# A change to a kernel

A Trainium2 kernel in Tile for eight cores. Each change is traced through the code before it is run; then its result is given, and at the end why.

## The inputs

From the reference program:

~~~python
kernel_name = 'mk_macaron_d1_jaxref_r4_bfa9d4'
~~~

The reference program's inputs, by name, type and shape, before any split over the cores:

~~~text
L0_attn_x: bfloat16 [8, 512, 256]
L0_attn_Wk: bfloat16 [256, 256]
L0_attn_Wq: bfloat16 [256, 256]
L0_attn_Wv: bfloat16 [256, 256]
L0_attn_Wo: bfloat16 [256, 256]
L0_attn_bo: bfloat16 [256]
L0_ffn_gate_w: bfloat16 [8, 256]
L0_ffn_shared_gate: bfloat16 [512, 256]
L0_ffn_shared_up: bfloat16 [512, 256]
L0_ffn_shared_down: bfloat16 [256, 512]
L0_ffn_r_gate: bfloat16 [8, 512, 256]
L0_ffn_r_up: bfloat16 [8, 512, 256]
L0_ffn_r_down: bfloat16 [8, 256, 512]
~~~

## The kernel

This version passes the check below.

~~~python
import concourse.bass as bass
import concourse.tile as tile
from concourse import mybir
from concourse.replica_groups import CoreAddress, get_dma_mask_from_physical, logical_to_physical_core_id
BF = mybir.dt.bfloat16
F16 = mybir.dt.float16
F32 = mybir.dt.float32
ALU = mybir.AluOpType
ACTF = mybir.ActivationFunctionType
AX = mybir.AxisListType
ALL = ("core_a", "core_b", "hbm")
def input_shard_spec():
    return {
        "L0_attn_x": (ALL, None, None),
        "L0_ffn_r_gate": (ALL, None, None),
        "L0_ffn_r_up": (ALL, None, None),
        "L0_ffn_r_down": (ALL, None, None),
    }
def A(t):
    return t[tuple(slice(None) for _ in t.shape)]
def bc(ap, dim, n):
    shape = list(ap.shape)
    shape[dim] = n
    return ap.broadcast_to(shape)
class K:
    def __init__(self, tc, ins, outs):
        self.tc, self.nc, self.ins, self.outs = tc, tc.nc, ins, outs
    def ps(self, shape, dt=F32, tag="ps"):
        self.n += 1
        return self.psum.tile(shape, dt, name=f"{tag}{self.n}", tag=tag, bufs={"ps": 6, "pv": 2}[tag])
    def sb(self, shape, dt, name, tag=None):
        return self.sbuf.tile(shape, dt, name=name, tag=tag or name)
    def consts(self):
        nc = self.nc
        sb = self.sb
        import numpy as np
        import ml_dtypes
        p = np.arange(128)
        cols = {}
        cols["idb"] = np.eye(128)
        cols["U"] = (p[:, None] < p[None, :]).astype(float)
        cols["ist"] = (p[:, None] % 64 == np.arange(64)[None]).astype(float)
        ist = cols.pop("ist")
        cols["i325"] = np.tile(3.25 * ist, (1, 4))
        cols["i7"] = np.tile(7.0 * ist, (1, 4))
        row = np.arange(128) % 32
        ind = np.zeros((128, 128))
        ind[row == 0, :64] = -1.0
        ind[row == 1, 64:] = -1.0
        cols["ind"] = ind
        cols["pool16"] = (p[:, None] // 8 == np.arange(16)[None]) * 0.125
        half = (p[:, None] // 64 == np.arange(2)[None]).astype(float)
        cols["bones"] = np.repeat(half, 64, axis=1)
        cols["b32"] = np.repeat(half, 16, axis=1)
        def table(cols, npdt, dt, nm, eng):
            data = np.concatenate(list(cols.values()), axis=1).astype(npdt)
            t = sb([data.shape[0], data.shape[1]], dt, nm)
            eng.dma_start(out=t[:], in_=A(nc.inline_tensor(data, name="tab_" + nm)))
            o = 0
            for k, v in cols.items():
                setattr(self, k, t[:, o:o + v.shape[1]])
                o += v.shape[1]
        table({"idb": cols.pop("idb")}, ml_dtypes.bfloat16, BF, "cid", nc.sync)
        def later():
            fc = {}
            fc["sid"] = p[:, None] + 128.0 * np.arange(8)[None]
            fc["rev8"] = np.tile(8.0 - np.arange(8)[None], (128, 4))
            fc["mask2"] = (p[:, None] % 32 // 16 == np.arange(2)[None]).astype(float)
            fc["hm"] = half
            table(fc, np.float32, F32, "cf32", nc.sync)
            self.rev8 = self.rev8.rearrange("p (a b) -> p a b", a=4)
            table(cols, ml_dtypes.bfloat16, BF, "cbf", nc.sync)
            for k in ("i325", "i7"):
                setattr(self, k, getattr(self, k).rearrange("p (a b) -> p a b", a=4))
            self.bones = self.bones.rearrange("p (a b) -> p a b", a=2)
            self.b32 = self.b32.rearrange("p (a b) -> p a b", a=2)
            hc = {"idh": np.eye(128), "iotas": np.tile(np.arange(1024.0)[None], (128, 1))}
            table(hc, np.float16, F16, "cf16", nc.sync)
        self.eps = sb([128, 1], F32, "eps")
        nc.vector.memset(self.eps[:], 1e-5)
        self.mhalf = sb([128, 4], F32, "mhalf")
        nc.vector.memset(self.mhalf[:], -0.5)
        self.ones = sb([128, 128], BF, "ones")
        nc.vector.memset(self.ones[:], 1.0)
        self.nones = sb([128, 128], BF, "nones")
        nc.vector.memset(self.nones[:], -1.0)
        self.onesh = sb([128, 128], F16, "onesh")
        nc.vector.memset(self.onesh[:], 1.0)
        return later
    def copy(self, eng, out, in_):
        if eng == "a":
            self.last_copy = {"a": self.nc.scalar.copy(out, in_)}
        else:
            self.nc.vector.tensor_copy(out, in_)
    def wpiece(self, pieces, out, nat, tag="ps"):
        nc = self.nc
        for i0 in range(0, len(pieces), 4):
            part = pieces[i0:i0 + 4]
            n = len(part) * 128
            pt = self.ps([128, n], BF, tag)
            for i, (m, a, j) in enumerate(part):
                nc.tensor.transpose(pt[:, i * 128:(i + 1) * 128], nat[m][:, a, j * 128:(j + 1) * 128], self.idb[:])
            self.copy("da"[i0 // 4 % 2], out[:, i0 * 128:i0 * 128 + n], pt[:])
    def layernorm(self, x, nm, engs, groups, pool=False):
        nc = self.nc
        st = self.sb([128, 4, 6], F32, nm + "st")
        mv = self.sb([128, 4, 2], F32, nm + "mv")
        rs = self.sb([128, 4], F32, nm + "rs")
        ln = self.sb([128, 4], F32, nm + "ln")
        nmr = self.sb([128, 4], F32, nm + "nmr")
        hi = self.sb([128, 4, 256], BF, nm + "hi")
        for k in groups:
            for c in k:
                nc.vector.bn_stats(st[:, c, :], x[c])
            for c in k:
                nc.vector.bn_aggr(mv[:, c, :], st[:, c, :])
            r = slice(k[0], k[-1] + 1)
            if pool:
                nc.vector.tensor_scalar(ln[:, r], mv[:, r, 1], 1e-5, None, ALU.add)
                last = nc.gpsimd.tensor_tensor(rs[:, r], ln[:, r], self.mhalf[:, r], ALU.pow)
            else:
                nc.scalar.activation(ln[:, r], mv[:, r, 1], ACTF.Ln, bias=self.eps[:])
                last = nc.scalar.activation(rs[:, r], ln[:, r], ACTF.Exp, scale=-0.5)
            if any(engs[c] == "a" for c in k):
                nc.vector.scalar_tensor_tensor(nmr[:, r], mv[:, r, 0], -1.0, rs[:, r], ALU.mult, ALU.mult)
            for c in k:
                if engs[c] == "a":
                    nc.scalar.activation(hi[:, c, :], x[c], ACTF.Identity, scale=rs[:, c:c + 1], bias=nmr[:, c:c + 1])
                else:
                    nc.vector.tensor_scalar(hi[:, c, :], x[c], mv[:, c, 0:1], rs[:, c:c + 1], ALU.subtract, ALU.mult)
        return hi, rs, last
    def split(self, src, nm, shape, tags=(None, None)):
        hi, lo = self.sb(shape, BF, nm + "_h", tag=tags[0]), self.sb(shape, BF, nm + "_l", tag=tags[1])
        self.nc.vector.tensor_copy(A(hi), src)
        self.nc.vector.tensor_tensor(A(lo), src, A(hi), ALU.subtract)
        return hi, lo
    def gate_weights(self, gw):
        nc, sb = self.nc, self.sb
        sm = sb([8, 1], F32, "gsm")
        nc.vector.reduce_sum(sm[:], gw[:], AX.X)
        nc.vector.tensor_scalar(sm[:], sm[:], 1.0 / 256, None, ALU.mult)
        gc = sb([8, 256], F32, "gc")
        nc.vector.tensor_scalar(gc[:], gw[:], sm[:], None, ALU.subtract)
        parts = self.split(gc[:], "gc", [8, 256])
        gp = self.ps([128, 2, 2, 8], BF)
        self.gwT = sb([128, 2, 2, 8], BF, "gwT")
        for k in range(2):
            for h in range(2):
                nc.tensor.transpose(gp[:, k, h, :], parts[k][:, h * 128:(h + 1) * 128], self.idb[0:8, 0:8])
        nc.vector.tensor_copy(self.gwT[:], gp[:])
    def logits1(self, xT):
        lg = self.ps([128, 4, 8], tag="pv")
        for c in range(4):
            for k in range(4):
                self.nc.tensor.matmul(lg[:, c, :], xT[:, k % 2, c * 128:(c + 1) * 128], self.gwT[:, k // 2, k % 2, :], start=(k == 0), stop=(k == 3))
        return lg
    def wo_gate(self):
        nc, sb = self.nc, self.sb
        tp = self.ps([128, 2, 256], BF, "pv")
        for h in range(2):
            for d in range(2):
                nc.tensor.transpose(tp[:, h, d * 128:(d + 1) * 128], self.wo[:, d, h * 128:(h + 1) * 128], self.idb[:])
        woT = sb([128, 2, 256], BF, "woT")
        nc.scalar.copy(woT[:], tp[:])
        bp = self.ps([128, 2, 2], BF, "pv")
        for h in range(2):
            nc.tensor.transpose(bp[:, h, 0:1], self.bo[0:1, h * 128:(h + 1) * 128], self.idb[0:1, 0:1])
        boT = sb([128, 2], BF, "boT")
        nc.vector.tensor_copy(boT[:], bp[:, :, 0])
        gp = self.ps([128, 2, 8], tag="pv")
        for d in range(2):
            for k in range(4):
                nc.tensor.matmul(gp[:, d, :], woT[:, k % 2, d * 128:(d + 1) * 128], self.gwT[:, k // 2, k % 2, :], start=(k == 0), stop=(k == 3))
        self.wog = self.split(gp[:], "wog", [128, 2, 8])
        gb = self.ps([1, 8], tag="pv")
        for k in range(4):
            nc.tensor.matmul(gb[:], boT[:, k % 2:k % 2 + 1], self.gwT[:, k // 2, k % 2, :], start=(k == 0), stop=(k == 3))
        self.bog = self.split(gb[:], "bog", [1, 8])
    def logits_x1(self):
        nc = self.nc
        lg = self.ps([128, 4, 8])
        for c in range(4):
            t = slice(c * 128, (c + 1) * 128)
            terms = [(self.x1T[i][:, h, t], self.gwT[:, k, h, :]) for i, k in ((0, 0), (0, 1), (1, 0)) for h in range(2)]
            terms += [(self.ones[0:1, :], b[:]) for b in self.bog]
            for i, (l, r) in enumerate(terms):
                nc.tensor.matmul(lg[:, c, :], l, r, start=(i == 0), stop=(i == len(terms) - 1))
        self.lgx1 = self.sb([128, 4, 8], F32, "lgx1")
        nc.vector.tensor_copy(self.lgx1[:], lg[:])
    def logits2(self, oT):
        lg = self.ps([128, 4, 8], tag="pv")
        nc = self.nc
        for c in range(4):
            t = slice(c * 128, (c + 1) * 128)
            terms = [(oT[:, d, t], w[:, d, :]) for w in self.wog for d in (1, 0)]
            for i, (l, r) in enumerate(terms):
                nc.tensor.matmul(lg[:, c, :], l, r, start=(i == 0), stop=(i == len(terms) - 1))
        out = self.sb([128, 4, 8], F32, "lg2")
        nc.vector.tensor_add(out[:], lg[:], self.lgx1[:])
        return out
    def warm(self, n):
        w = self.ps([128, 512], tag="pv")
        for i in range(n):
            self.nc.tensor.matmul(w[:], self.wall[0][:, 0, 0:128], self.wall[0][:, 0, 0:512], start=True, stop=True)
    def xtrans(self, xn, out, engs):
        nc = self.nc
        for h in range(2):
            pt = self.ps([128, 512], BF)
            for c in range(4):
                nc.tensor.transpose(pt[:, c * 128:(c + 1) * 128], xn[:, c, h * 128:(h + 1) * 128], self.idb[:])
            self.copy(engs[h], out[:, h, :], pt[:])
    def wg(self, W, h, f):
        return W[0][:, h * 512 + f * 128:h * 512 + (f + 1) * 128]
    def wu(self, W, h, f):
        if f < 3:
            return W[0][:, 1024 + h * 384 + f * 128:1024 + h * 384 + (f + 1) * 128]
        return W[1][:, h * 128:(h + 1) * 128]
    def wd(self, W, f):
        return W[1][:, 256 + f * 256:256 + (f + 1) * 256]
    def ffn(self, x, xs, nm, two_phase, logits, engs):
        nc, tc = self.nc, self.tc
        sb, ps = self.sb, self.ps
        PE = mybir.EngineType.PE
        with tc.manual_schedule(engines={PE}):
            if not two_phase:
                for c in range(4):
                    self.copy("a", x[:, c, :], xs[c])
            with tc.high_priority():
                if two_phase:
                    hi, rs, ex = self.layernorm(xs, "f", engs, [(0, 1, 2, 3)])
                    with tc.issue_after(self.evac.ins):
                        self.silu_table = nc.scalar.preload_act_table_set("silu_and_others")
                else:
                    hi, rs, _ = self.layernorm(xs, "f", engs, [(0, 1, 2, 3)], pool=True)
                pre = self.silu_table
            lg = logits()
            with tc.high_priority():
                mx = sb([128, 4], F32, "mx")
                nc.vector.reduce_max(mx[:], lg[:], AX.X)
                eq = sb([128, 4, 8], F32, "eq")
                nc.vector.tensor_tensor(eq[:], lg[:], bc(mx[:].unsqueeze(2), 2, 8), ALU.is_ge)
                nc.vector.tensor_mul(eq[:], eq[:], self.rev8[:])
                mc = sb([128, 4], F32, "mc")
                nc.vector.reduce_max(mc[:], eq[:], AX.X)
                oh = sb([128, 4, 8], BF, "oh")
                nc.vector.tensor_tensor(oh[:], eq[:], bc(mc[:].unsqueeze(2), 2, 8), ALU.is_equal)
                sc = sb([128, 4], F32, "sc")
                nc.vector.tensor_tensor(sc[:], mx[:], rs[:], ALU.mult)
                with tc.issue_after(pre.ins):
                    nc.scalar.activation(sc[:], sc[:], ACTF.Tanh, scale=0.5)
                nc.vector.tensor_scalar(sc[:], sc[:], 0.5, 0.5, ALU.mult, ALU.add)
            if not two_phase:
                self.warm(16)
            hT = sb([128, 2, 512], BF, "fhT")
            with tc.high_priority():
                self.xtrans(hi, hT, "ad")
            if two_phase:
                self.shared_weights(0)
            def shared_gu(f):
                g_, u_ = ps([128, 512]), ps([128, 512])
                for h in range(2):
                    nc.tensor.matmul(g_[:], self.wg(self.shw, h, f), hT[:, h, :], start=(h == 0), stop=(h == 1))
                for h in range(2):
                    nc.tensor.matmul(u_[:], self.wu(self.shw, h, f), hT[:, h, :], start=(h == 0), stop=(h == 1))
                return g_, u_
            sh = sb([128, 4, 512], BF, "sh")
            def shared_act(f, gu):
                sg = self.sbuf2.tile([128, 512], BF, name=f"ssg{f}{nm}", tag="ssg")
                with tc.issue_after(pre.ins):
                    nc.scalar.activation(sg[:], gu[0][:], ACTF.Silu)
                with tc.issue_after(placed.ins):
                    nc.vector.scalar_tensor_tensor(sh[:, f, :], gu[1][:], 0.5, sg[:], ALU.mult, ALU.mult)
            with tc.high_priority():
                rk = ps([128, 4, 8])
                for c in range(4):
                    nc.tensor.matmul(rk[:, c, :], self.U[:], oh[:, c, :], start=True, stop=(c == 0))
                    for c2 in range(c):
                        nc.tensor.matmul(rk[:, c, :], self.ones[:], oh[:, c2, :], start=False, stop=(c2 == c - 1))
                t = sb([128, 4, 8], F32, "rkt")
                nc.vector.tensor_mul(t[:], rk[:], oh[:])
                rank = sb([128, 4], F32, "rank")
                nc.vector.reduce_sum(rank[:], t[:], AX.X)
                slot = sb([128, 4], F32, "slot")
                nc.vector.tensor_scalar(slot[:], mc[:], -128.0, 1024.0, ALU.mult, ALU.add)
                nc.vector.tensor_add(slot[:], slot[:], rank[:])
                ov = sb([128, 4], F32, "ov")
                nc.vector.tensor_scalar(ov[:], rank[:], 128.0, None, ALU.is_ge)
                nc.vector.scalar_tensor_tensor(slot[:], ov[:], 4096.0, slot[:], ALU.mult, ALU.add)
                P = sb([128, 4, 1024], BF, "P", tag="big1")
                for c in range(4):
                    placed = nc.vector.tensor_scalar(P[:, c, :], self.iotas[:], slot[:, c:c + 1], sc[:, c:c + 1], ALU.is_equal, ALU.mult)
            for f in range(4):
                if f == 2 and two_phase:
                    self.shared_weights(1)
                shared_act(f, shared_gu(f))
            PT = sb([128, 8, 512], BF, "PT", tag="big2")
            xsT = sb([128, 2, 1024], BF, "xsT")
            for hf in range(2):
                for h in range(2):
                    pp = ps([128, 512])
                    for c in range(4):
                        nc.tensor.matmul(pp[:], hi[:, c, h * 128:(h + 1) * 128], P[:, c, hf * 512:(hf + 1) * 512], start=(c == 0), stop=(c == 3))
                    self.copy("da"[h], xsT[:, h, hf * 512:(hf + 1) * 512], pp[:])
            dg = sb([128, 4, 128], F16, "dg")
            for c in range(4):
                nc.vector.tensor_scalar(dg[:, c, :], self.idh[:], slot[:, c:c + 1], None, ALU.mult)
            ovs = sb([128, 1], F32, "ovs")
            nc.vector.reduce_sum(ovs[:], ov[:], AX.X)
            ovb = sb([128, 1], BF, "ovb")
            nc.vector.tensor_copy(ovb[:], ovs[:])
            srow_p = ps([128, 512])
            for c in range(4):
                nc.tensor.matmul(srow_p[:, c * 128:(c + 1) * 128], self.onesh[:], dg[:, c, :], start=True, stop=True)
            srow = sb([128, 512], F16, "srow")
            nc.scalar.copy(srow[:], srow_p[:])
            ovp = ps([1, 1])
            nc.tensor.matmul(ovp[:], ovb[:], self.ones[:, 0:1], start=True, stop=True)
            ovi = sb([1, 1], mybir.dt.int32, "ovi")
            nc.vector.tensor_copy(ovi[:], ovp[:])
            ye = sb([128, 8, 256], BF, "ye")
            he = sb([128, 8, 512], BF, "he")
            sg = sb([128, 8, 512], BF, "sg")
            def W(e):
                return (self.wall[0][:, e, :], self.wall[1][:, e, :])
            def gu(p_, base, fn, e, fs):
                for i, f in enumerate(fs):
                    for h in range(2):
                        nc.tensor.matmul(p_[:, i * 128:(i + 1) * 128], fn(W(e), h, f), xsT[:, h, e * 128:(e + 1) * 128], start=(h == 0), stop=(h == 1))
            def silu(e, g_):
                with tc.issue_after(pre.ins):
                    nc.scalar.activation(sg[:, e, :], g_[:], ACTF.Silu)
            last = [None]
            def down(e):
                y_ = ps([128, 256])
                for f in range(4):
                    nc.tensor.matmul(y_[:], he[:, e, f * 128:(f + 1) * 128], self.wd(W(e), f), start=(f == 0), stop=(f == 3))
                last[0] = nc.scalar.copy(ye[:, e, :], y_[:])
                nc.vector.tensor_scalar(PT[:, e, :], srow[:], self.sid[:, e:e + 1], 0.5, ALU.is_equal, ALU.mult)
            if two_phase:
                for e in range(8):
                    g_ = ps([128, 512])
                    gu(g_, 0, self.wg, e, range(4))
                    silu(e, g_)
                    u_ = ps([128, 384])
                    gu(u_, 0, self.wu, e, range(3))
                    nc.vector.tensor_mul(he[:, e, :384], u_[:], sg[:, e, :384])
                for e in range(9):
                    if e < 8:
                        u_ = ps([128, 128])
                        gu(u_, 0, self.wu, e, range(3, 4))
                        nc.vector.tensor_mul(he[:, e, 384:], u_[:], sg[:, e, 384:])
                    if e:
                        down(e - 1)
            else:
                for e in range(9):
                    if e < 8:
                        g_ = ps([128, 512])
                        gu(g_, 0, self.wg, e, range(4))
                        silu(e, g_)
                        u_ = ps([128, 512])
                        gu(u_, 0, self.wu, e, range(4))
                        nc.vector.tensor_mul(he[:, e, :], u_[:], sg[:, e, :])
                    if e:
                        down(e - 1)
            if two_phase:
                with tc.issue_after(last[0].ins):
                    nc.scalar.preload_act_table_set("natural_log_exp_and_others")
            self.overflow(ovi, ov, oh, sc, hi, x, pre, nm, two_phase)
            fin = [ps([128, 256])[:] for c in range(4)]
            for c in range(4):
                y_ = fin[c]
                for f in range(4):
                    nc.tensor.matmul(y_, sh[:, f, c * 128:(c + 1) * 128], self.wd(self.shw, f), start=(f == 0), stop=False)
                for e in range(8):
                    nc.tensor.matmul(y_, PT[:, e, c * 128:(c + 1) * 128], ye[:, e, :], start=False, stop=(e == 7 and not two_phase))
                if two_phase:
                    nc.tensor.matmul(y_, self.idb[:], x[:, c, :], start=False, stop=True)
                else:
                    nc.vector.tensor_add(self.xo[:, c, :], y_, x[:, c, :])
        return fin
    def overflow(self, ovi, ov, oh, sc, hi, x, pre, nm, restore):
        nc, tc = self.nc, self.tc
        sb, ps = self.sb, self.ps
        cnt = nc.values_load(ovi[0:1, 0:1], min_val=0, max_val=512)
        with tc.If(cnt > 0), tc.manual_schedule(engines={mybir.EngineType.Activation}):
            nc.scalar.preload_act_table_set("silu_and_others")
            xs = sb([128, 4, 256], BF, "ovxs")
            for c in range(4):
                nc.vector.tensor_scalar(xs[:, c, :], hi[:, c, :], sc[:, c:c + 1], None, ALU.mult)
            xT = sb([128, 2, 512], BF, "ovxT")
            self.xtrans(xs, xT, "da")
            m = sb([128, 4, 8], F32, "ovm")
            nc.vector.tensor_tensor(m[:], oh[:], bc(ov[:].unsqueeze(2), 2, 8), ALU.mult)
            nc.vector.tensor_scalar(m[:], m[:], 0.5, None, ALU.mult)
            with tc.For_i(0, 8) as e:
                W = [w[:, bass.ds(e, 1), :].rearrange("p a f -> p (a f)") for w in self.wall]
                me = sb([128, 4, 1], F32, "ovme")
                nc.vector.tensor_copy(me[:], m[:, :, bass.ds(e, 1)])
                h_ = sb([128, 4, 512], BF, "ovh", tag="xsT")
                for f in range(4):
                    g_, u_ = ps([128, 512]), ps([128, 512])
                    for h in range(2):
                        nc.tensor.matmul(g_[:], self.wg(W, h, f), xT[:, h, :], start=(h == 0), stop=(h == 1))
                    for h in range(2):
                        nc.tensor.matmul(u_[:], self.wu(W, h, f), xT[:, h, :], start=(h == 0), stop=(h == 1))
                    s_ = sb([128, 512], BF, "ovs_")
                    nc.scalar.activation(s_[:], g_[:], ACTF.Silu)
                    nc.vector.tensor_mul(h_[:, f, :], u_[:], s_[:])
                for c in range(4):
                    y_ = ps([128, 256])
                    for f in range(4):
                        nc.tensor.matmul(y_[:], h_[:, f, c * 128:(c + 1) * 128], self.wd(W, f), start=(f == 0), stop=(f == 3))
                    nc.vector.scalar_tensor_tensor(x[:, c, :], y_[:], me[:, c, :], x[:, c, :], ALU.mult, ALU.add)
            if restore:
                nc.scalar.preload_act_table_set("natural_log_exp_and_others")
    def attn(self, x1p):
        nc, tc = self.nc, self.tc
        sb, ps = self.sb, self.ps
        with tc.high_priority():
            xn, _, _ = self.layernorm(x1p, "a", "dada", [(0,), (1,), (2,), (3,)])
        with tc.manual_schedule(engines={mybir.EngineType.PE}):
            return self.attn_body(x1p, xn)
    def attn_body(self, x1p, xn):
        nc, tc = self.nc, self.tc
        sb, ps = self.sb, self.ps
        F = self.filler(x1p, xn)
        def warm(n):
            for i in range(n):
                nc.tensor.matmul(wbank[:], self.wall[0][:, 0, 0:128], self.wall[0][:, 0, 0:512], start=True, stop=True)
        wbank = ps([128, 512])
        self.wo_gate()
        warm(8)
        with tc.high_priority():
            xlp = ps([128, 2, 64], tag="pv")
            for h in range(2):
                for c in range(4):
                    nc.tensor.matmul(xlp[:, h, c * 16:(c + 1) * 16], xn[:, c, h * 128:(h + 1) * 128], self.pool16[:], start=True, stop=True)
            xlT = sb([128, 2, 64], BF, "xlT")
            nc.vector.tensor_copy(xlT[:], xlp[:])
        F["xnT"](0)
        warm(1)
        with tc.high_priority():
            qlp = ps([128, 2, 64], tag="pv")
            klp = ps([128, 2, 64], tag="pv")
            for dst, w in ((qlp, self.wq), (klp, self.wk)):
                for d in range(2):
                    for h in range(2):
                        nc.tensor.matmul(dst[:, d, :], w[:, h, d * 128:(d + 1) * 128], xlT[:, h, :], start=(h == 0), stop=(h == 1))
            QL = sb([128, 2, 2, 64], BF, "QL")
            KL = sb([128, 2, 2, 64], BF, "KL")
            for par in range(2):
                nc.vector.tensor_scalar(QL[:, :, par, :], qlp[:], self.mask2[:, par:par + 1], 0.25, ALU.mult, ALU.mult)
            klT = sb([128, 2, 64], BF, "klT")
            nc.scalar.copy(klT[:], klp[:])
        self.QL, self.KL, self.klT = QL, KL, klT
        F["xnT"](1)
        warm(2)
        with tc.high_priority():
            X, XT, XX, cc = [], [], [], []
            l2 = [ps([128, 2, 64], tag="pv" if g % 2 else "ps") for g in range(4)]
            for d in range(2):
                for g in range(4):
                    r = slice(32 * g, 32 * g + 32)
                    nc.tensor.matmul(l2[g][:, d, :], QL[r, d], klT[r, d, :], start=True, stop=True)
        F["KL"]()
        F["kT"](0)
        F["kT"](1)
        F["qT"](0)
        F["qT"](1)
        warm(2)
        with tc.high_priority():
            m2 = [sb([128, 4], F32, f"m2{G}") for G in range(2)]
            e2 = [sb([128, 4, 64], F32, f"e2{G}") for G in range(2)]
            r2 = [sb([128, 4], F32, f"r2{G}") for G in range(2)]
            for G in range(2):
                for gl in range(2):
                    nc.vector.reduce_max(m2[G][:, 2 * gl:2 * gl + 2], l2[2 * G + gl][:], AX.X, negate=True)
            for i in range(4):
                nc.scalar.activation(e2[0][:, i, :], l2[i // 2][:, i % 2, :], ACTF.Exp, bias=m2[0][:, i:i + 1], accum_out=r2[0][:, i:i + 1])
            for gl in range(2):
                i = slice(2 * gl, 2 * gl + 2)
                nc.vector.tensor_tensor(e2[1][:, i, :], l2[2 + gl][:], bc(m2[1][:, i].unsqueeze(2), 2, 64), ALU.add)
            nc.scalar.activation(e2[1][:], e2[1][:], ACTF.Exp)
            for G in range(2):
                if G:
                    nc.vector.reduce_sum(r2[1][:], e2[1][:], AX.X)
                nc.vector.reciprocal(r2[G][:], r2[G][:])
                XX.append(sb([128, 8, 64], BF, f"X{G}"))
                X.append(XX[G][:, 4:8])
                nc.vector.tensor_tensor(X[G], e2[G][:], bc(r2[G][:].unsqueeze(2), 2, 64), ALU.mult)
        def transposed(G):
            with tc.high_priority():
                xt = ps([128, 4, 64], BF, tag="pv")
                for i in range(4):
                    for par in range(2):
                        r = slice(par * 64, par * 64 + 64)
                        nc.tensor.transpose(xt[r, i, :], X[G][r, i, :], self.idb[r, r])
                XT.append(XX[G][:, 0:4])
                nc.scalar.copy(XT[G], xt[:])
                cs = ps([128, 4, 64], tag="pv")
                nc.tensor.matmul(cs[:], self.bones[:], X[G], start=True, stop=True)
                cm = sb([128, 4], F32, f"cm{G}")
                nc.vector.reduce_max(cm[:], cs[:], AX.X)
                nc.vector.reciprocal(cm[:], cm[:])
                cc.append(bc(cm[:].unsqueeze(2), 2, 64))
        def mm(out, l, rr):
            for i in range(4):
                for par in range(2):
                    r = slice(par * 64, par * 64 + 64)
                    m = nc.tensor.matmul(out[r, i, :], l[r, i, :], rr[r, i, :], start=True, stop=True)
            return m
        zy = XX
        self.queue = {"d": [], "a": []}
        def steps(G):
            if G:
                yield
                yield
            for it in range(6):
                def tl(nm, n=1, dt=BF):
                    return self.sbuf2.tile([128, n * 4, 64], dt, name=f"{nm}{G}_{it}", tag=f"{nm}{G}")
                last = it == 5
                Am, B, H, A2, D, new = tl("A"), tl("B"), tl("H", 1, F32), tl("A2"), tl("D"), tl("zy", 2)
                z, y = zy[G][:, 0:4], zy[G][:, 4:8]
                with tc.high_priority():
                    a = ps([128, 4, 64], tag="pv")
                    mm(a, XT[G], z)
                    if it == 0:
                        nc.vector.tensor_tensor(Am[:], a[:], cc[G], ALU.mult)
                    else:
                        nc.scalar.copy(Am[:], a[:])
                    nc.vector.tensor_tensor(B[:], Am[:], self.i7, ALU.subtract)
                    nc.vector.scalar_tensor_tensor(H[:], Am[:], -3.75, self.i325, ALU.mult, ALU.add)
                yield
                with tc.high_priority():
                    b = ps([128, 4, 64], tag="pv")
                    mm(b, Am, Am)
                    nc.scalar.copy(A2[:], b[:])
                yield
                with tc.high_priority():
                    q = ps([128, 4, 64], tag="pv")
                    mm(q, A2, B)
                    nc.vector.scalar_tensor_tensor(D[:], q[:], -0.25, H[:], ALU.mult, ALU.add)
                yield
                with tc.high_priority():
                    c = ps([128, 8, 64], tag="pv")
                    if not last:
                        mm(c[:, 0:4], y, D)
                    mm(c[:, 4:8], D, y)
                    for k in ((1,) if last else (0, 1)):
                        k = slice(4 * k, 4 * k + 4)
                        if it == 0:
                            nc.vector.tensor_tensor(new[:, k], c[:, k], cc[G], ALU.mult)
                        else:
                            nc.scalar.copy(new[:, k], c[:, k])
                    zy[G] = new
                yield
        run = [steps(G) for G in range(2)]
        transposed(0)
        F["v"](0)
        transposed(1)
        F["v"](2)
        F["warm"] = warm
        gaps = {
            0: [("s3max", 0)], 2: [("x1t", 1, 0)], 4: [("x1t", 1, 1)], 6: [("x1t", 0, 0)], 8: [("x1t", 0, 1)],
            10: [("m3T", 0)], 11: [("s3max", 1)], 13: [("e3", 0, 0)], 16: [("e3", 0, 1)],
            21: [("m3T", 1)], 22: [("s1max", 0)], 24: [("e3", 1, 0)], 27: [("e3", 1, 1)],
            31: [("W", 0)], 32: [("m1T", 0)], 33: [("s1max", 1)], 35: [("e1", 0, 0)], 37: [("e1", 0, 1)],
            39: [("W", 1)], 41: [("den", 0)], 43: [("m1T", 1)], 44: [("e1", 1, 0)], 46: [("e1", 1, 1)], 47: [("lg",)],
        }
        ET = mybir.EngineType
        with tc.manual_schedule(engines={ET.DVE, ET.Activation}):
            for i in range(52):
                if next(run[i % 2], 0) == 0:
                    continue
                for piece in gaps.get(i, [("warm", 1)] if i < 20 else ()):
                    F[piece[0]](*piece[1:])
                if i % 8 in (2, 3, 6, 7):
                    self.pop("d")
                if i % 8 in (1, 4, 5, 7):
                    self.pop("a")
            F["den"](1)
            self.pop("d", 99)
            self.pop("a", 99)
        T = self.T
        x1h, x1l = T["x1"]
        xp = [ps([128, 256], tag="ps") for c in range(4)]
        def opened(c):
            for i, (l, r_) in enumerate(((self.idb, x1h[:, c, :]), (self.idb, x1l[:, c, :]), (self.ones, self.bo[:]))):
                nc.tensor.matmul(xp[c][:], l[:], r_, start=(i == 0), stop=False)
        opened(0)
        with tc.high_priority():
            Mb = self.Mb
            mp = ps([128, 8, 16], tag="pv")
            for G in range(2):
                for i in range(4):
                    p = 4 * (i % 2) + 2 * G + i // 2
                    for par in range(2):
                        r = slice(par * 64, par * 64 + 64)
                        nc.tensor.matmul(mp[r, p, :], zy[G][r, 4 + i, :], T["W"][r, p, :], start=True, stop=True)
            opened(1)
            opened(2)
            for par in range(2):
                nc.vector.tensor_copy(Mb[64 * par:64 * par + 64, :, par, :], mp[64 * par:64 * par + 64])
            oT = sb([128, 2, 512], BF, "oT")
            num = [ps([128, 512], tag="pv") for d in range(2)]
            for d in range(2):
                for g in range(4):
                    nc.tensor.matmul(num[d][g * 32:(g + 1) * 32, :], Mb[:, d * 4 + g], T["E1"][:, d * 4 + g, :], start=True, stop=True)
            opened(3)
            for hf in range(2):
                t = slice(hf * 256, hf * 256 + 256)
                for d in range(2):
                    done = nc.vector.tensor_mul(oT[:, d, t], num[d][:, t], T["rden"][:, d, t])
            self.o_done = done
            for c in range(4):
                for d in range(2):
                    nc.tensor.matmul(xp[c][:], oT[:, d, c * 128:(c + 1) * 128], self.wo[:, d, :], start=False, stop=(d == 1))
        return xp, oT
    def later(self, e, tag, fn):
        self.queue[e].append((tag, fn))
    def pop(self, e, n=1):
        for _ in range(min(n, len(self.queue[e]))):
            self.queue[e].pop(0)[1]()
    def need(self, e, tag):
        while any(t == tag for t, _ in self.queue[e]):
            self.pop(e)
    def filler(self, x1p, xn):
        nc, tc = self.nc, self.tc
        sb, ps = self.sb, self.ps
        T = self.T = {}
        x1h = sb([128, 4, 256], BF, "x1h", tag="sh")
        x1l = sb([128, 4, 256], BF, "x1l", tag="xsT")
        x1f = sb([128, 4, 256], F32, "x1f", tag="x2")
        T["x1"] = x1h, x1l
        for c in range(4):
            nc.scalar.copy(x1f[:, c, :], x1p[c])
            nc.gpsimd.tensor_copy(x1h[:, c, :], x1f[:, c, :])
            nc.gpsimd.tensor_tensor(x1l[:, c, :], x1f[:, c, :], x1h[:, c, :], ALU.subtract)
        xnT = sb([128, 2, 512], BF, "fhT")
        def xnt(h):
            pt = ps([128, 512], BF)
            for c in range(4):
                nc.tensor.transpose(pt[:, c * 128:(c + 1) * 128], xn[:, c, h * 128:(h + 1) * 128], self.idb[:])
            self.copy("ad"[h], xnT[:, h, :], pt[:])
        kT = sb([128, 2, 512], BF, "kT")
        qT = sb([128, 2, 512], BF, "qT")
        def kl():
            for par in range(2):
                nc.gpsimd.tensor_scalar(self.KL[:, :, par, :], self.klT[:], self.mask2[:, par:par + 1], None, ALU.mult)
        def proj(dst, w, d, scale):
            p_ = ps([128, 512])
            for h in range(2):
                nc.tensor.matmul(p_[:], w[:, h, d * 128:(d + 1) * 128], xnT[:, h, :], start=(h == 0), stop=(h == 1))
            nc.scalar.mul(dst[:, d, :], p_[:], scale)
        v = sb([128, 4, 8, 33], BF, "v")
        nc.gpsimd.memset(v[:, :, :, 32:33], 1.0)
        def s3max(d):
            bank = [ps([128, 512]) for g in range(4)]
            for g in range(4):
                r = slice(32 * g, 32 * g + 32)
                nc.tensor.matmul(bank[g][:], self.QL[r, d], kT[r, d, :], start=True, stop=True)
            for g in range(4):
                self.later("d", f"m3{d}", lambda g=g: nc.vector.reduce_max(self.m3[:, d, g, 0:1], bank[g][:], AX.X))
        def s1max(d):
            bank = [ps([128, 4, 2, 64]) for g in range(4)]
            for c in range(4):
                for g in range(4):
                    r = slice(32 * g, 32 * g + 32)
                    nc.tensor.matmul(bank[g][:, c], qT[r, d, c * 128:(c + 1) * 128], self.KL[r, d], start=True, stop=True)
            for g in range(4):
                self.later("d", f"m1{d}", lambda g=g: nc.vector.reduce_max(self.m1[:, :, d, g, 0:2], bank[g][:], AX.X))
        E3 = sb([128, 4, 8, 128], BF, "E3", tag="big1")
        E1 = sb([128, 8, 512], BF, "E1", tag="big2")
        m3T = sb([128, 2, 128], BF, "m3T")
        m1T = sb([128, 2, 512], BF, "m1T")
        rden = sb([128, 2, 512], F32, "rden", tag="ye")
        T["E1"], T["rden"] = E1, rden
        def m3t(d):
            self.need("d", f"m3{d}")
            m3p = ps([128, 128], BF)
            nc.tensor.transpose(m3p[:], self.m3[:, d].rearrange("p a b -> p (a b)"), self.idb[:])
            self.later("d", f"m3T{d}", lambda: nc.vector.tensor_copy(m3T[:, d], m3p[:]))
        def e3(d, k):
            self.need("d", f"m3T{d}")
            gs = (2 * k, 2 * k + 1)
            bank = {g: ps([128, 4, 128]) for g in gs}
            for c in range(4):
                for g in gs:
                    r = slice(32 * g, 32 * g + 32)
                    nc.tensor.matmul(bank[g][:, c, :], self.nones[r, :], m3T[r, d, :], start=True, stop=False)
                for g in gs:
                    r = slice(32 * g, 32 * g + 32)
                    nc.tensor.matmul(bank[g][:, c, :], kT[r, d, c * 128:(c + 1) * 128], self.QL[r, d], start=False, stop=True)
            for g in gs:
                self.later("a", f"E3{d}", lambda g=g: nc.scalar.activation(E3[:, :, d * 4 + g, :], bank[g][:], ACTF.Exp))
        def m1t(d):
            self.need("d", f"m1{d}")
            m1p = ps([128, 512], BF)
            for c in range(4):
                nc.tensor.transpose(m1p[:, c * 128:(c + 1) * 128], self.m1[:, c, d].rearrange("p a b -> p (a b)"), self.idb[:])
            self.later("d", f"m1T{d}", lambda: nc.vector.tensor_copy(m1T[:, d, :], m1p[:]))
        def e1(d, k):
            self.need("d", f"m1T{d}")
            gs = (2 * k, 2 * k + 1)
            bank = {g: ps([128, 512]) for g in gs}
            for g in gs:
                r = slice(32 * g, 32 * g + 32)
                nc.tensor.matmul(bank[g][:], self.KL[r, d], qT[r, d, :], start=True, stop=False)
            for g in gs:
                r = slice(32 * g, 32 * g + 32)
                nc.tensor.matmul(bank[g][:], self.ind[r, :], m1T[r, d, :], start=False, stop=True)
            for g in gs:
                self.later("a", f"E1{d}", lambda g=g: nc.scalar.activation(E1[:, d * 4 + g, :], bank[g][:], ACTF.Exp))
        def vproj(c0):
            p_ = ps([128, 2, 8, 32])
            for c in range(2):
                for h in range(2):
                    nc.tensor.matmul(p_[:, c], xnT[:, h, (c0 + c) * 128:(c0 + c + 1) * 128], self.wv[:, h, :], start=(h == 0), stop=(h == 1))
            nc.scalar.copy(v[:, c0:c0 + 2, :, 0:32], p_[:])
        def den(d):
            self.need("a", f"E1{d}")
            dn = ps([128, 512])
            for g in range(4):
                nc.tensor.matmul(dn[g * 32:(g + 1) * 32, :], self.b32[:], E1[:, d * 4 + g, :], start=True, stop=True)
            def inv():
                nc.scalar.activation(rden[:, d, :], rden[:, d, :], ACTF.Exp, scale=-1.0)
                if d == 1:
                    self.silu_table = nc.scalar.preload_act_table_set("silu_and_others")
            self.later("a", "den", lambda: nc.scalar.activation(rden[:, d, :], dn[:], ACTF.Ln))
            self.later("a", "den", inv)
        self.x1T = [sb([128, 2, 512], BF, "x1hT", tag="xT"), sb([128, 2, 512], BF, "x1lT", tag="x")]
        def x1t(i, h):
            pt = ps([128, 512], BF)
            for c in range(4):
                nc.tensor.transpose(pt[:, c * 128:(c + 1) * 128], (x1h, x1l)[i][:, c, h * 128:(h + 1) * 128], self.idb[:])
            self.later("a", "x1T", lambda: nc.scalar.copy(self.x1T[i][:, h, :], pt[:]))
        rw = sb([128, 8, 1], F32, "rw")
        T["W"] = sb([128, 8, 16], BF, "Wst")
        def values(d):
            self.need("a", f"E3{d}")
            wp = ps([128, 4, 33])
            k = slice(4 * d, 4 * d + 4)
            for p in range(4):
                for c in range(4):
                    nc.tensor.matmul(wp[:, p, :], E3[:, c, 4 * d + p, :], v[:, c, 4 * d + p, :], start=(c == 0), stop=(c == 3))
            def norm():
                nc.vector.reciprocal(rw[:, k], wp[:, :, 32:33])
                for par in range(2):
                    r = slice(par * 64, par * 64 + 64)
                    nc.vector.tensor_tensor(T["W"][r, k], wp[r, :, par * 16:par * 16 + 16], bc(rw[r, k], 2, 16), ALU.mult)
            self.later("d", "W", norm)
        def lg():
            self.need("a", "x1T")
            self.logits_x1()
        return {"xnT": xnt, "KL": kl, "kT": lambda d: proj(kT, self.wk, d, 1.0), "qT": lambda d: proj(qT, self.wq, d, 0.25),
                "v": vproj, "s3max": s3max, "s1max": s1max, "m3T": m3t, "e3": e3, "m1T": m1t, "e1": e1, "W": values,
                "den": den, "x1t": x1t, "lg": lg}
    def run(self):
        tc, nc, ins = self.tc, self.nc, self.ins
        self.n = 0
        groups = [list(range(8))]
        with tc.sbuf_pool(name="sbuf", bufs=1) as self.sbuf, tc.sbuf_pool(name="sbuf2", bufs=2) as self.sbuf2, \
                tc.psum_pool(name="psum", bufs=4) as self.psum:
            sb = self.sb
            later = self.consts()
            own, shn = {}, {}
            every = sb([128, 8, 4, 256], BF, "every")
            nc.gpsimd.memset(every[:, 6:8], 0.0)
            def load(d, pre, k, a, eng, key):
                i = ("gate", "up", "down").index(k) + (3 if d is shn else 0)
                d[k] = every[:, i].rearrange("p c f -> p (c f)").rearrange("p (a f) -> p a f", a=a)
                eng.dma_start(out=d[k], in_=A(ins[key]).flatten().rearrange("(a p f) -> p a f", a=a, p=128))
            gw = sb([8, 256], BF, "gw")
            load(own, "own", "gate", 4, nc.scalar, "L0_ffn_r_gate")
            nc.sync.dma_start(out=gw[:], in_=ins["L0_ffn_gate_w"][:, :])
            x = sb([128, 4, 256], BF, "x")
            nc.sync.dma_start(out=x[:], in_=A(ins["L0_attn_x"]).flatten().rearrange("(c p f) -> p c f", c=4, p=128))
            load(own, "own", "up", 4, nc.scalar, "L0_ffn_r_up")
            load(own, "own", "down", 2, nc.sync, "L0_ffn_r_down")
            for k in ("o",):
                t = sb([128, 2, 256], BF, "w" + k)
                setattr(self, "w" + k, t)
                nc.sync.dma_start(out=t[:], in_=A(ins["L0_attn_W" + k]).flatten().rearrange("(a p f) -> p a f", a=2, p=128))
            self.bo = sb([128, 256], BF, "bo")
            nc.gpsimd.memset(self.bo[:], 0.0)
            nc.sync.dma_start(out=self.bo[0:1, :], in_=A(ins["L0_attn_bo"]).unsqueeze(0))
            later()
            load(shn, "shn", "gate", 4, nc.scalar, "L0_ffn_shared_gate")
            load(shn, "shn", "up", 4, nc.sync, "L0_ffn_shared_up")
            load(shn, "shn", "down", 2, nc.scalar, "L0_ffn_shared_down")
            for k in ("q", "k", "v"):
                t = sb([128, 2, 256], BF, "w" + k)
                setattr(self, "w" + k, t)
                nc.sync.dma_start(out=t[:], in_=A(ins["L0_attn_W" + k]).flatten().rearrange("(a p f) -> p a f", a=2, p=128))
            self.m3 = sb([128, 2, 4, 32], BF, "m3")
            self.m1 = sb([128, 4, 2, 4, 32], BF, "m1")
            self.Mb = sb([128, 8, 2, 16], BF, "Mb")
            for t in (self.m3, self.m1, self.Mb):
                nc.gpsimd.memset(A(t), 0.0)
            nc.scalar.preload_act_table_set("natural_log_exp_and_others")
            wown = [sb([128, n], BF, f"wown{i}") for i, n in enumerate((1792, 1280))]
            self.wall = [sb([128, 8, n], BF, f"wall{i}") for i, n in enumerate((1792, 1280))]
            self.shw = [sb([128, n], BF, f"shw{i}") for i, n in enumerate((1792, 1280))]
            pa = [("gate", a, j) for j in range(2) for a in range(4)] + [("up", a, j) for j in range(2) for a in range(3)]
            pb = [("up", 3, j) for j in range(2)] + [("down", a, j) for j in range(4) for a in range(2)]
            PE = mybir.EngineType.PE
            with tc.manual_schedule(engines={PE}):
                self.wpiece(pa, wown[0], own)
                with tc.high_priority():
                    self.gate_weights(gw)
                self.wpiece(pb, wown[1], own)
                with tc.collective(replica_groups=groups, shared_outs=[self.wall[0][:], self.wall[1][:]], sems=2) as cc:
                    for i in range(2):
                        cc.remote_dma_broadcast_einops(self.wall[i][:], wown[i][:], remote_sem=cc.sems[i], repeat="R p f -> S p R f")
                    for i in range(2):
                        cc.wait_inc(cc.sems[i], 16, acquire=[self.wall[i][:]])
                xT = sb([128, 2, 512], BF, "xT")
                self.xtrans(x, xT, "da")
                self.evac = self.last_copy["a"]
            def shared_weights(i):
                self.wpiece((pa, pb)[i], self.shw[i], shn)
            self.shared_weights = shared_weights
            self.xo = sb([128, 4, 256], BF, "xo")
            x1p = self.ffn(x, [x[:, c, :] for c in range(4)], "f1", True, lambda: self.logits1(xT), "dada")
            x2p, oT = self.attn(x1p)
            x2 = sb([128, 4, 256], F32, "x2")
            self.ffn(x2, [t[:] for t in x2p], "f2", False, lambda: self.logits2(oT), "dada")
            self.send(every, self.xo, groups)
    def send(self, every, xo, groups):
        tc, nc = self.tc, self.nc
        out = self.outs[0]
        with tc.collective(replica_groups=groups, shared_outs=[every[:]], sems=4) as cc:
            for arm in tc.SwitchCoreId([mybir.EngineType.Pool]):
                r = arm.logical % 8
                base = arm.logical - r
                if r == 0:
                    n = 0
                    for s in range(1, 8):
                        n += bin(self.route(arm, s, 0)[2]).count("1")
                    for c in range(4):
                        cc.wait_inc(cc.sems[c], n, acquire=[every[:, :, c, :]])
                    cc.wait_entry_barrier(synchronizes=[every[:]])
                else:
                    pid, rid, mask = self.route(arm, r, 0)
                    for c in range(4):
                        cc.remote_dma(every[:, r, c, :], xo[:, c, :], remote_sem=cc.sems[c], pid=pid, routing_id=rid, dma_engine_mask=mask)
        for c in range(4):
            nc.scalar.dma_start(out=out[0, c * 128:(c + 1) * 128, :], in_=xo[:, c, :])
            nc.sync.dma_start(out=out[1:8, c * 128:(c + 1) * 128, :].rearrange("r p f -> p r f"), in_=every[:, 1:8, c, :])
    def route(self, arm, src, dst):
        base = arm.logical - arm.logical % 8
        a = logical_to_physical_core_id(base + src, arm.node_id_4)
        b = logical_to_physical_core_id(base + dst, arm.node_id_4)
        to = CoreAddress.from_physical(b)
        return to.pnc, to.rid, get_dma_mask_from_physical(a, b)
def kernel(tc, ins, outs):
    K(tc, ins, outs).run()
~~~

## The check

Each version is built for the chip and then run in the instruction-level simulator with its race detector on. The run must end, and the outputs must be finite and agree with the reference within bounds. A version can fail by a data race, a semaphore race, a deadlock, NaN or inf, wrong values, a read of memory that it has not written, or a refusal by the build. The simulator fills memory that was never written with NaN and refuses most reads of bytes that still belong to an earlier tile. Tile gives a tile its slot at its first write; tiles of one tag take their slots in the order in which the code first writes them, while other ready work may be reordered; a deadlock over slots is found when the kernel is built.

## Change 1, to the kernel above

~~~diff
--- before.py
+++ after.py
@@ -198,8 +198,8 @@
         out = self.sb([128, 4, 8], F32, "lg2")
         nc.vector.tensor_add(out[:], lg[:], self.lgx1[:])
         return out
-    def warm(self, n):
-        w = self.ps([128, 512], tag="pv")
+    def warm(self, n, tag="ps"):
+        w = self.ps([128, 512], tag=tag)
         for i in range(n):
             self.nc.tensor.matmul(w[:], self.wall[0][:, 0, 0:128], self.wall[0][:, 0, 0:512], start=True, stop=True)
     def xtrans(self, xn, out, engs):
@@ -250,7 +250,7 @@
                     nc.scalar.activation(sc[:], sc[:], ACTF.Tanh, scale=0.5)
                 nc.vector.tensor_scalar(sc[:], sc[:], 0.5, 0.5, ALU.mult, ALU.add)
             if not two_phase:
-                self.warm(16)
+                self.warm(16, "pv")
             hT = sb([128, 2, 512], BF, "fhT")
             with tc.high_priority():
                 self.xtrans(hi, hT, "ad")
@@ -559,13 +559,12 @@
         F["v"](0)
         transposed(1)
         F["v"](2)
-        F["warm"] = warm
+        F["warm"] = self.warm
         gaps = {
-            0: [("s3max", 0)], 2: [("x1t", 1, 0)], 4: [("x1t", 1, 1)], 6: [("x1t", 0, 0)], 8: [("x1t", 0, 1)],
-            10: [("m3T", 0)], 11: [("s3max", 1)], 13: [("e3", 0, 0)], 16: [("e3", 0, 1)],
-            21: [("m3T", 1)], 22: [("s1max", 0)], 24: [("e3", 1, 0)], 27: [("e3", 1, 1)],
-            31: [("W", 0)], 32: [("m1T", 0)], 33: [("s1max", 1)], 35: [("e1", 0, 0)], 37: [("e1", 0, 1)],
-            39: [("W", 1)], 41: [("den", 0)], 43: [("m1T", 1)], 44: [("e1", 1, 0)], 46: [("e1", 1, 1)], 47: [("lg",)],
+            0: [("s3max", 0)], 2: [("x1t", 1, 0)], 3: [("x1t", 1, 1)], 5: [("x1t", 0, 0)], 7: [("x1t", 0, 1)],
+            8: [("m3T", 0)], 9: [("s3max", 1)], 12: [("e3", 0)], 16: [("m3T", 1)], 17: [("s1max", 0)],
+            20: [("e3", 1)], 24: [("m1T", 0)], 25: [("s1max", 1)], 26: [("W", 0)], 31: [("e1", 0)],
+            32: [("m1T", 1)], 33: [("W", 1)], 38: [("e1", 1)], 39: [("den", 0)], 40: [("lg",)], 46: [("den", 1)],
         }
         ET = mybir.EngineType
         with tc.manual_schedule(engines={ET.DVE, ET.Activation}):
@@ -578,7 +577,6 @@
                     self.pop("d")
                 if i % 8 in (1, 4, 5, 7):
                     self.pop("a")
-            F["den"](1)
             self.pop("d", 99)
             self.pop("a", 99)
         T = self.T
@@ -679,10 +677,9 @@
             self.need("d", f"m3{d}")
             m3p = ps([128, 128], BF)
             nc.tensor.transpose(m3p[:], self.m3[:, d].rearrange("p a b -> p (a b)"), self.idb[:])
-            self.later("d", f"m3T{d}", lambda: nc.vector.tensor_copy(m3T[:, d], m3p[:]))
-        def e3(d, k):
-            self.need("d", f"m3T{d}")
-            gs = (2 * k, 2 * k + 1)
+            nc.vector.tensor_copy(m3T[:, d], m3p[:])
+        def e3(d):
+            gs = range(4)
             bank = {g: ps([128, 4, 128]) for g in gs}
             for c in range(4):
                 for g in gs:
@@ -698,10 +695,9 @@
             m1p = ps([128, 512], BF)
             for c in range(4):
                 nc.tensor.transpose(m1p[:, c * 128:(c + 1) * 128], self.m1[:, c, d].rearrange("p a b -> p (a b)"), self.idb[:])
-            self.later("d", f"m1T{d}", lambda: nc.vector.tensor_copy(m1T[:, d, :], m1p[:]))
-        def e1(d, k):
-            self.need("d", f"m1T{d}")
-            gs = (2 * k, 2 * k + 1)
+            nc.vector.tensor_copy(m1T[:, d, :], m1p[:])
+        def e1(d):
+            gs = range(4)
             bank = {g: ps([128, 512]) for g in gs}
             for g in gs:
                 r = slice(32 * g, 32 * g + 32)
@@ -743,12 +739,10 @@
             for p in range(4):
                 for c in range(4):
                     nc.tensor.matmul(wp[:, p, :], E3[:, c, 4 * d + p, :], v[:, c, 4 * d + p, :], start=(c == 0), stop=(c == 3))
-            def norm():
-                nc.vector.reciprocal(rw[:, k], wp[:, :, 32:33])
-                for par in range(2):
-                    r = slice(par * 64, par * 64 + 64)
-                    nc.vector.tensor_tensor(T["W"][r, k], wp[r, :, par * 16:par * 16 + 16], bc(rw[r, k], 2, 16), ALU.mult)
-            self.later("d", "W", norm)
+            nc.vector.reciprocal(rw[:, k], wp[:, :, 32:33])
+            for par in range(2):
+                r = slice(par * 64, par * 64 + 64)
+                nc.vector.tensor_tensor(T["W"][r, k], wp[r, :, par * 16:par * 16 + 16], bc(rw[r, k], 2, 16), ALU.mult)
         def lg():
             self.need("a", "x1T")
             self.logits_x1()
~~~

### Trace

1. Diff in order.
- `warm(self, n, tag="ps")`: the PSUM tag of a write-only [128,512] fp32 tile (one bank) becomes a parameter.
- ffn: `self.warm(16, "pv")`, the tag used before.
- `F["warm"] = self.warm`: warm pieces in the loop take a fresh "ps" tile instead of `wbank`.
- `gaps`: new positions; `e3` and `e1` are called once per d; `den` 1 moves to i=46.
- `F["den"](1)` after the loop is removed.
- `m3t`, `m1t`: the DVE copy out of PSUM is immediate, no longer queued.
- `e3`, `e1`: four "ps" banks at once, and no `need` on m3T/m1T.
- `values`: reciprocal and two multiplies are immediate.

2. Names. `F[piece[0]](*piece[1:])` gives `self.warm(1)`, `e3(0)`, `e1(0)`, `m3t(0)`, `den(1)`, `lg()`, and all match the new signatures. In `values`, `k = slice(4 * d, 4 * d + 4)` still precedes its use, and `self.n` still makes tile names unique.

3. Which i run their gap? `steps(0)` yields 6*4 = 24 times: i = 0, 2, ..., 46. `steps(1)` yields 26 times: i = 1, 3, ..., 51. At i=48 and 50 `next` returns 0 and the body is skipped. No key of `gaps` is 48 or 50; i=46 is the 24th yield of G=0, so `("den", 1)` is called.

4. Can the six "ps" banks run out? PE, DVE and Activation all keep code order here, so a bank whose reader is popped later in the code than the seventh tile's first write could close a cycle. Held banks are counted as d readers plus a readers. Pops of d fall at i%8 in (2,3,6,7), pops of a at (1,4,5,7).
- i=0: s3max(0), 4d. i=1: warm makes 5 for a moment; it has no reader, so 4 remain.
- i=2: x1t makes 5, pop d leaves 3d+1a. i=3: 5, then 2d+2a.
- i=4: warm 5, pop a leaves 2d+1a. i=5: 4, then 2d+1a.
- i=6: warm 4, then 1d+1a. i=7: x1t 3, then 0d+1a.
- i=8: m3T(0) needs one and frees it. i=9: s3max(1), 4d+1a = 5, then 4d.
- i=10: warm 5, 3d left. i=11: warm 4, 2d left.
- i=12: e3(0), 2d+4a = 6, exactly full; pop a leaves 5.
- i=13: warm, 6; pop a leaves 2d+2a.
- i=14: warm 5, then 1d+2a. i=15: warm 4, then 0d+1a.

5. Middle trips.
- i=16: m3T(1), 2 at most. i=17: s1max(0), 4d+1a = 5, then 4d.
- i=18 and 19: warm 5 and 4, leaving 2d.
- i=20: e3(1), 6; pop a leaves 5. Warm stops here because `i < 20` is false.
- i=21: 2d+2a. i=22: 1d+2a. i=23: 0d+1a.
- i=24: m1T(0), 2. i=25: s1max(1), 5, then 4d.
- i=26: W(0) makes 5, read at once; 3d left. i=27: 2d. i=30: 1d.
- i=31: e1(0), 1d+4a = 5, then 3a.

6. Last trips.
- i=32: m1T(1), 4. i=33: W(1), 4, then 2a. i=36 and 37: 0a.
- i=38: e1(1), 4a. i=39: den(0) adds dn, 5; pop leaves 3 E1 banks plus dn.
- i=40: lg takes one, 5, read at once. i=41, 44, 45: the remaining E1 reads, leaving dn.
- i=46: den(1), two dn banks. i=47 pops Ln 0, i=49 its Exp, and `self.pop("a", 99)` does Ln 1 and Exp 1 before `xp` takes four banks.
The peak is 6 of 6. Does `wbank` hold a seventh? Its last write is `warm(2)` ahead of the softmax block, since the loop no longer calls the local `warm`; its bank is released by then. The v projections and `l2` tiles are read by instructions emitted before the loop.

7. Do reads still follow their writes? m3(0) is popped at 2, 3, 6, 7, before m3T(0) at 8. m3(1) is popped at 10, 11, 14, 15, before 16. m1(0): 18, 19, 22, 23, before 24. m1(1): 26, 27, 30, 31, before 32. The `need` calls on m3 and m1 remain in any case. The copies into `m3T` and `m1T` are emitted inside `m3t`/`m1t`, so the dropped `need` in `e3`/`e1` is replaced by position: 8 before 12, 16 before 20, 24 before 31, 32 before 38.

8. E3(0) readers are popped at 12, 13, 15, 17, and E3(1) at 20, 21, 23, 25; W runs at 26 and 33 behind `self.need("a", f"E3{d}")`. E1(0) is done by 37, before den(0) at 39; E1(1) is done at 45, before den(1) at 46. x1T is popped at 4, 5, 7, 9, before lg at 40. `T["W"]` is written at 26 and 33, before `mp`.

9. Four row groups in `e3` and `e1`: could two share a bank, or clear each other's bits? `bank = {g: ps(...)}` gives each row group its own tile, hence its own bank. Within bank g, `start=True` for block c comes after block c-1 was stopped. The Trainium skill's PSUM page states that `first_mm` clears bits, not data, across the bank, so finished blocks stay intact. In `e1` the one group per bank opens and closes unbroken.

10. Could a warm matmul collide with the next tile in its bank? Warm uses all 128 rows, so any later matmul overlaps its row groups, and the TensorE page of the Trainium skill has matmuls starting and completing in program order. The warm operand `self.wall[0]` was filled and already used by phase one.

11. Operands of the moved `values` ops: `wp` is the only PSUM input, `rw[r, k]` and `T["W"][r, k]` share the start partition 0 or 64, and the dtypes are unchanged. `rw` is written for both halves by the reciprocal just above.

12. Activation table: `inv` for d=1 sets `self.silu_table` during the final pop, after every Exp and Ln of the attention. The second ffn normalises with `pool=True`, so no Ln follows. `pre = self.silu_table` therefore finds the new instruction.

13. Are DVE or Activation waits cyclic? Each immediate copy depends on a transpose or matmul just emitted, and everything ahead of it on DVE depends on earlier PE work. Six slots were never exceeded in code order, so code order itself is a valid schedule.

14. Forecast: a pass. The riskiest place is `e3` with four banks at i=12 and 20, followed by warm at i=13, which fills the sixth bank exactly; the pops under `if i % 8 in (2, 3, 6, 7)` and `(1, 4, 5, 7)` leave just enough, and `F["warm"] = self.warm` frees the bank that `wbank` would have held.

Verdict before the run: it passes the check (chance of passing: 90 in 100).

### Result

The version passed the check.

## Why change 1 passed

A near version deadlocked:

~~~text
concourse.bass_interp.DeadlockException: Deadlock detected!
Tile ps137_1311 (needed by I-1315, InstMatmult from kernel.py::687) is waiting for a slot of tag 'ps' of pool 'psum' (bufs=6); all of that tag's slots are held by ps129_1258, ps130_1259, ps134_1308, ps135_1309, ps136_1310, ps86_917.
If the tiles on a line above must be live at the same time, raise bufs= for their tag or give some of them another tag.
Core 0, ins I-1316, InstMatmult from kernel.py::690 deadlocked waiting for instruction I-1315, InstMatmult from kernel.py::687 to start in instruction I-1316
[cut]
~~~

From that version to this one:

~~~diff
--- before.py
+++ after.py
@@ -199,6 +199,6 @@
         nc.vector.tensor_add(out[:], lg[:], self.lgx1[:])
         return out
-    def warm(self, n):
-        w = self.ps([128, 512], tag="pv")
+    def warm(self, n, tag="ps"):
+        w = self.ps([128, 512], tag=tag)
         for i in range(n):
             self.nc.tensor.matmul(w[:], self.wall[0][:, 0, 0:128], self.wall[0][:, 0, 0:512], start=True, stop=True)
@@ -251,5 +251,5 @@
                 nc.vector.tensor_scalar(sc[:], sc[:], 0.5, 0.5, ALU.mult, ALU.add)
             if not two_phase:
-                self.warm(16)
+                self.warm(16, "pv")
             hT = sb([128, 2, 512], BF, "fhT")
             with tc.high_priority():
@@ -560,5 +560,5 @@
         transposed(1)
         F["v"](2)
-        F["warm"] = warm
+        F["warm"] = self.warm
         gaps = {
             0: [("s3max", 0)], 2: [("x1t", 1, 0)], 3: [("x1t", 1, 1)], 5: [("x1t", 0, 0)], 7: [("x1t", 0, 1)],
~~~

The tightest place is `e3` at i=12. Two `s3max` banks of d=1 are still unread and `e3(0)` takes four more, which makes 6 of the 6 "ps" slots. `F["warm"] = self.warm` keeps it there: each warm piece takes a fresh tile with no reader, so its slot comes back. `wbank` is last written by `warm(2)` before the loop.

In the near version `F["warm"] = warm` keeps writing `wbank` through i=19, so the demand at i=12 is 2 + 4 + 1 = 7. The message lists six holders. Counting the `ps` calls in code order (`self.n`) makes ps86 `wbank`, ps129 and ps130 the two unread `s3max` banks, and ps134 to ps136 three `e3` banks. ps137 is then the fourth `e3` bank. None can be freed: the later `wbank` writes stand behind `e3` in the manual PE order, and the pops that read the `s3max` banks come at i=14 and 15, behind DVE work that needs later PE results.

In the original kernel `wbank` lived as long, but `e3` took two banks per call. The rule, that a slot is held until the tile's last access and that a manually ordered engine cannot pass the instruction waiting for one, comes from the code's schedule and the message.

On a chip. No chip run of this version is shown, and a pass in the simulator leaves that open.

The trace in hindsight. Steps 4 to 6 decided it, with the slot count per trip and the question whether `wbank` holds a seventh. Recounted: 4d+1a at i=9, 2d+4a at i=12, 2d+3a plus a warm tile at i=13, 2d+4a at i=20; the peak is 6. The pop positions of m3, m1, E3, E1 and x1T in steps 7 and 8 also recount as stated. The pass settles that the exact fit of six builds, as step 13 argued. The near version's message bears out the closing remark of step 14 about the bank `wbank` would have held.

To carry over. When a change makes a piece take more PSUM tiles at once under a manual order, count the live tiles of that tag at each trip, including a scratch tile whose last write comes later in the loop.
